# ScalarE work in the attention front: an early Exp table load in the second layer, and the order of the first slot's exponentials against the copy of the transposed maxima

A Trainium2 kernel in raw Bass, reviewed for correctness before it was run.

## The reference

~~~python
import numpy as np
import jax
import jax.numpy as jnp
def _softmax(x, axis=-1):
    return jax.nn.softmax(x, axis=axis)
def _gelu(x):
    return jax.nn.gelu(x, approximate=True)
def _silu(x):
    return jax.nn.silu(x)
def _sigmoid(x):
    return jax.nn.sigmoid(x)
def _layernorm(x, axis=-1, eps=1e-05):
    m = jnp.mean(x, axis=axis, keepdims=True)
    v = jnp.var(x, axis=axis, keepdims=True)
    return (x - m) / jnp.sqrt(v + eps)
def _scatter_add(tgt, idx, src, axis=0):
    return tgt.at[idx].add(src)
def _segment_sum(src, seg, n):
    return jax.ops.segment_sum(src, seg, n)
kernel_name = 'mk_macaron_d2_jaxref_r8_87f0fd'
def setup_inputs(seed: int=0):
    np.random.seed(seed)
    _w = jnp.asarray
    def _L0_attn_setup():
        import jax, jax.numpy as jnp
        import numpy as np
        import math
        D_MODEL = 128
        N_HEADS = 16
        HEAD_DIM = D_MODEL // N_HEADS
        BAND_RADIUS = 2
        BAND_VAL = 0.1
        def _band_mask(S, dtype):
            i = jnp.arange(S)
            band = (jnp.abs(i[:, None] - i[None, :]) <= BAND_RADIUS).astype(dtype) * BAND_VAL
            return band[None, None, :, :]
        key = jax.random.key(seed)
        ks = jax.random.split(key, 12)
        B, S = (4, 256)
        scale = 1.0 / math.sqrt(D_MODEL)
        inp = {'x': jax.random.normal(ks[0], (B, S, D_MODEL), dtype=jnp.float32), 'ocr_context': jax.random.normal(ks[1], (B, S, D_MODEL), dtype=jnp.float32), 'Wq': jax.random.normal(ks[2], (D_MODEL, D_MODEL), dtype=jnp.float32) * scale, 'bq': jnp.zeros((D_MODEL,), dtype=jnp.float32), 'Wk': jax.random.normal(ks[3], (D_MODEL, D_MODEL), dtype=jnp.float32) * scale, 'bk': jnp.zeros((D_MODEL,), dtype=jnp.float32), 'Wv': jax.random.normal(ks[4], (D_MODEL, D_MODEL), dtype=jnp.float32) * scale, 'bv': jnp.zeros((D_MODEL,), dtype=jnp.float32), 'Wo': jax.random.normal(ks[5], (D_MODEL, D_MODEL), dtype=jnp.float32) * scale, 'bo': jnp.zeros((D_MODEL,), dtype=jnp.float32), 'ocr_bias': jax.random.normal(ks[6], (D_MODEL,), dtype=jnp.float32)}
        return inp
    _L0_attn_in = _L0_attn_setup()
    def _L0_ffn_setup():
        import jax, jax.numpy as jnp
        import numpy as np
        D_MODEL = 128
        M = 64
        INNER = 16
        key = jax.random.key(seed)
        ks = jax.random.split(key, 9)
        def init(k, shape, fan_in):
            bound = 1.0 / np.sqrt(fan_in)
            return jax.random.uniform(k, shape, jnp.float32, -bound, bound)
        x = jax.random.normal(ks[0], (16, 512, D_MODEL), dtype=jnp.float32)
        Win = init(ks[1], (D_MODEL, M), D_MODEL)
        bin_ = init(ks[2], (M,), D_MODEL)
        W1 = init(ks[3], (M, INNER), 1)
        b1 = init(ks[4], (M, INNER), 1)
        W2 = init(ks[5], (M, INNER), INNER)
        b2 = init(ks[6], (M,), INNER)
        Wout = init(ks[7], (M, D_MODEL), M)
        bout = init(ks[8], (D_MODEL,), M)
        return {'x': x, 'Win': Win, 'bin_': bin_, 'W1': W1, 'b1': b1, 'W2': W2, 'b2': b2, 'Wout': Wout, 'bout': bout}
    _L0_ffn_in = _L0_ffn_setup()
    def _L1_attn_setup():
        import jax, jax.numpy as jnp
        import numpy as np
        from math import sqrt
        N_HEAD = 16
        W_SCALE = 0.02
        def _reference_tuple_inner(x, W_dq, W_uq, W_dkv, W_uk, W_uv, W_o):
            B, T, C = x.shape
            nh = N_HEAD
            hs = C // nh
            n_kvl = W_dkv.shape[0]
            k_eff = (W_dq.T @ W_uq.T @ W_uk).reshape(nh, hs, n_kvl)
            v_eff = jnp.transpose((W_uv.T @ W_o.T).reshape(n_kvl, nh, hs), (1, 0, 2))
            c_kv = x @ W_dkv.T
            q = x @ W_dq.T @ W_uq.T
            q = q.reshape(B, T, nh, hs)
            q_lat = jnp.einsum('bqhd,hdl->bhql', q, k_eff)
            attn = jnp.einsum('bhql,bkl->bhqk', q_lat, c_kv) / sqrt(hs)
            causal = jnp.tril(jnp.ones((T, T), dtype=bool))
            attn = jnp.where(causal[None, None], attn, -jnp.inf)
            attn = jax.nn.softmax(attn, axis=-1)
            y_lat = jnp.einsum('bhqk,bkl->bhql', attn, c_kv)
            y = jnp.einsum('bhql,hld->bqhd', y_lat, v_eff).reshape(B, T, C)
            return (y, c_kv)
        key = jax.random.key(seed)
        ks = jax.random.split(key, 7)
        B, T, C = (2, 256, 128)
        QL, KVL = (64, 64)
        return {'x': jax.random.normal(ks[0], (B, T, C), dtype=jnp.float32), 'W_dq': jax.random.normal(ks[1], (QL, C), dtype=jnp.float32) * W_SCALE, 'W_uq': jax.random.normal(ks[2], (C, QL), dtype=jnp.float32) * W_SCALE, 'W_dkv': jax.random.normal(ks[3], (KVL, C), dtype=jnp.float32) * W_SCALE, 'W_uk': jax.random.normal(ks[4], (C, KVL), dtype=jnp.float32) * W_SCALE, 'W_uv': jax.random.normal(ks[5], (C, KVL), dtype=jnp.float32) * W_SCALE, 'W_o': jax.random.normal(ks[6], (C, C), dtype=jnp.float32) * W_SCALE}
    _L1_attn_in = _L1_attn_setup()
    def _L1_ffn_setup():
        import jax, jax.numpy as jnp
        import numpy as np
        BLOCK = 16
        _GRID = jnp.array([0.0, 0.5, 1.0, 1.5, 2.0, 3.0, 4.0, 6.0], dtype=jnp.float32)
        _MID = jnp.array([0.25, 0.75, 1.25, 1.75, 2.5, 3.5, 5.0], dtype=jnp.float32)
        def fp4_quant_dequant(x):
            shape = x.shape
            xb = x.reshape(shape[:-1] + (shape[-1] // BLOCK, BLOCK))
            scale = jnp.max(jnp.abs(xb), axis=-1, keepdims=True) / 6.0
            scale = jnp.maximum(scale, jnp.float32(1e-12))
            xn = xb / scale
            idx = jnp.searchsorted(_MID, jnp.abs(xn))
            q = _GRID[idx] * jnp.sign(xn) * scale
            return q.reshape(shape)
        def fp4_linear(x, w):
            xq = fp4_quant_dequant(x)
            wq = fp4_quant_dequant(w)
            return jnp.einsum('bsk,nk->bsn', xq, wq)
        key = jax.random.key(seed)
        k1, k2, k3, k4 = jax.random.split(key, 4)
        H, I = (128, 352)
        x = jax.random.normal(k1, (4, 512, H), dtype=jnp.float32)
        w_gate = jax.random.normal(k2, (I, H), dtype=jnp.float32) * 0.02
        w_up = jax.random.normal(k3, (I, H), dtype=jnp.float32) * 0.02
        w_down = jax.random.normal(k4, (H, I), dtype=jnp.float32) * 0.02
        return {'x': x, 'w_gate': w_gate, 'w_up': w_up, 'w_down': w_down}
    _L1_ffn_in = _L1_ffn_setup()
    _d = {'L0_attn_x': _L0_attn_in['x'], 'L0_attn_ocr_context': _L0_attn_in['ocr_context'], 'L0_attn_Wq': _L0_attn_in['Wq'], 'L0_attn_bq': _L0_attn_in['bq'], 'L0_attn_Wk': _L0_attn_in['Wk'], 'L0_attn_bk': _L0_attn_in['bk'], 'L0_attn_Wv': _L0_attn_in['Wv'], 'L0_attn_bv': _L0_attn_in['bv'], 'L0_attn_Wo': _L0_attn_in['Wo'], 'L0_attn_bo': _L0_attn_in['bo'], 'L0_attn_ocr_bias': _L0_attn_in['ocr_bias'], 'L0_ffn_Win': _L0_ffn_in['Win'], 'L0_ffn_bin_': _L0_ffn_in['bin_'], 'L0_ffn_W1': _L0_ffn_in['W1'], 'L0_ffn_b1': _L0_ffn_in['b1'], 'L0_ffn_W2': _L0_ffn_in['W2'], 'L0_ffn_b2': _L0_ffn_in['b2'], 'L0_ffn_Wout': _L0_ffn_in['Wout'], 'L0_ffn_bout': _L0_ffn_in['bout'], 'L1_attn_W_dq': _L1_attn_in['W_dq'], 'L1_attn_W_uq': _L1_attn_in['W_uq'], 'L1_attn_W_dkv': _L1_attn_in['W_dkv'], 'L1_attn_W_uk': _L1_attn_in['W_uk'], 'L1_attn_W_uv': _L1_attn_in['W_uv'], 'L1_attn_W_o': _L1_attn_in['W_o'], 'L1_ffn_w_gate': _L1_ffn_in['w_gate'], 'L1_ffn_w_up': _L1_ffn_in['w_up'], 'L1_ffn_w_down': _L1_ffn_in['w_down']}
    _x0 = _d['L0_attn_x']
    _d['L0_attn_x'] = jax.random.normal(jax.random.fold_in(jax.random.key(seed), 1), (8, 256, 128), dtype=_x0.dtype)
    del _x0
    return _d
def reference(L0_attn_x, L0_attn_ocr_context, L0_attn_Wq, L0_attn_bq, L0_attn_Wk, L0_attn_bk, L0_attn_Wv, L0_attn_bv, L0_attn_Wo, L0_attn_bo, L0_attn_ocr_bias, L0_ffn_Win, L0_ffn_bin_, L0_ffn_W1, L0_ffn_b1, L0_ffn_W2, L0_ffn_b2, L0_ffn_Wout, L0_ffn_bout, L1_attn_W_dq, L1_attn_W_uq, L1_attn_W_dkv, L1_attn_W_uk, L1_attn_W_uv, L1_attn_W_o, L1_ffn_w_gate, L1_ffn_w_up, L1_ffn_w_down):
    def _L0_attn_ref(x, ocr_context, Wq, bq, Wk, bk, Wv, bv, Wo, bo, ocr_bias):
        import jax, jax.numpy as jnp
        import numpy as np
        import math
        D_MODEL = 128
        N_HEADS = 16
        HEAD_DIM = D_MODEL // N_HEADS
        BAND_RADIUS = 2
        BAND_VAL = 0.1
        def _band_mask(S, dtype):
            i = jnp.arange(S)
            band = (jnp.abs(i[:, None] - i[None, :]) <= BAND_RADIUS).astype(dtype) * BAND_VAL
            return band[None, None, :, :]
        B, S, _ = x.shape
        q = x @ Wq.T + bq + ocr_bias
        k = x @ Wk.T + bk
        v = x @ Wv.T + bv
        q = q.reshape(B, S, N_HEADS, HEAD_DIM).transpose(0, 2, 1, 3)
        k = k.reshape(B, S, N_HEADS, HEAD_DIM).transpose(0, 2, 1, 3)
        v = v.reshape(B, S, N_HEADS, HEAD_DIM).transpose(0, 2, 1, 3)
        scores = jnp.einsum('bhsd,bhtd->bhst', q, k) / math.sqrt(HEAD_DIM)
        scores = scores + _band_mask(S, scores.dtype)
        attn = jax.nn.softmax(scores, axis=-1)
        out = jnp.einsum('bhst,bhtd->bhsd', attn, v)
        out = out.transpose(0, 2, 1, 3).reshape(B, S, D_MODEL)
        return out @ Wo.T + bo
    def _L0_ffn_ref(x, Win, bin_, W1, b1, W2, b2, Wout, bout):
        import jax, jax.numpy as jnp
        import numpy as np
        D_MODEL = 128
        M = 64
        INNER = 16
        s = jnp.einsum('btd,dm->btm', x, Win) + bin_
        h = jax.nn.relu(s[..., None] * W1 + b1)
        g = jnp.einsum('btmh,mh->btm', h, W2) + b2
        out = jnp.einsum('btm,md->btd', g, Wout) + bout
        return out
    def _L1_attn_ref(x, W_dq, W_uq, W_dkv, W_uk, W_uv, W_o):
        import jax, jax.numpy as jnp
        import numpy as np
        from math import sqrt
        N_HEAD = 16
        W_SCALE = 0.02
        def _reference_tuple_inner(x, W_dq, W_uq, W_dkv, W_uk, W_uv, W_o):
            B, T, C = x.shape
            nh = N_HEAD
            hs = C // nh
            n_kvl = W_dkv.shape[0]
            k_eff = (W_dq.T @ W_uq.T @ W_uk).reshape(nh, hs, n_kvl)
            v_eff = jnp.transpose((W_uv.T @ W_o.T).reshape(n_kvl, nh, hs), (1, 0, 2))
            c_kv = x @ W_dkv.T
            q = x @ W_dq.T @ W_uq.T
            q = q.reshape(B, T, nh, hs)
            q_lat = jnp.einsum('bqhd,hdl->bhql', q, k_eff)
            attn = jnp.einsum('bhql,bkl->bhqk', q_lat, c_kv) / sqrt(hs)
            causal = jnp.tril(jnp.ones((T, T), dtype=bool))
            attn = jnp.where(causal[None, None], attn, -jnp.inf)
            attn = jax.nn.softmax(attn, axis=-1)
            y_lat = jnp.einsum('bhqk,bkl->bhql', attn, c_kv)
            y = jnp.einsum('bhql,hld->bqhd', y_lat, v_eff).reshape(B, T, C)
            return (y, c_kv)
        return _reference_tuple_inner(x, W_dq, W_uq, W_dkv, W_uk, W_uv, W_o)[0]
    def _L1_ffn_ref(x, w_gate, w_up, w_down):
        import jax, jax.numpy as jnp
        import numpy as np
        BLOCK = 16
        _GRID = jnp.array([0.0, 0.5, 1.0, 1.5, 2.0, 3.0, 4.0, 6.0], dtype=jnp.float32)
        _MID = jnp.array([0.25, 0.75, 1.25, 1.75, 2.5, 3.5, 5.0], dtype=jnp.float32)
        def fp4_quant_dequant(x):
            shape = x.shape
            xb = x.reshape(shape[:-1] + (shape[-1] // BLOCK, BLOCK))
            scale = jnp.max(jnp.abs(xb), axis=-1, keepdims=True) / 6.0
            scale = jnp.maximum(scale, jnp.float32(1e-12))
            xn = xb / scale
            idx = jnp.searchsorted(_MID, jnp.abs(xn))
            q = _GRID[idx] * jnp.sign(xn) * scale
            return q.reshape(shape)
        def fp4_linear(x, w):
            xq = fp4_quant_dequant(x)
            wq = fp4_quant_dequant(w)
            return jnp.einsum('bsk,nk->bsn', xq, wq)
        gate = fp4_linear(x, w_gate)
        y = fp4_linear(x, w_up)
        h = jax.nn.silu(gate) * y
        return fp4_linear(h, w_down)
    x = L0_attn_x
    x = x + 0.5 * _L0_ffn_ref(_layernorm(x, axis=-1), L0_ffn_Win, L0_ffn_bin_, L0_ffn_W1, L0_ffn_b1, L0_ffn_W2, L0_ffn_b2, L0_ffn_Wout, L0_ffn_bout)
    x = x + _L0_attn_ref(_layernorm(x, axis=-1), L0_attn_ocr_context, L0_attn_Wq, L0_attn_bq, L0_attn_Wk, L0_attn_bk, L0_attn_Wv, L0_attn_bv, L0_attn_Wo, L0_attn_bo, L0_attn_ocr_bias)
    x = x + 0.5 * _L0_ffn_ref(_layernorm(x, axis=-1), L0_ffn_Win, L0_ffn_bin_, L0_ffn_W1, L0_ffn_b1, L0_ffn_W2, L0_ffn_b2, L0_ffn_Wout, L0_ffn_bout)
    x = x + 0.5 * _L1_ffn_ref(_layernorm(x, axis=-1), L1_ffn_w_gate, L1_ffn_w_up, L1_ffn_w_down)
    x = x + _L1_attn_ref(_layernorm(x, axis=-1), L1_attn_W_dq, L1_attn_W_uq, L1_attn_W_dkv, L1_attn_W_uk, L1_attn_W_uv, L1_attn_W_o)
    x = x + 0.5 * _L1_ffn_ref(_layernorm(x, axis=-1), L1_ffn_w_gate, L1_ffn_w_up, L1_ffn_w_down)
    return x
_drawn_inputs = setup_inputs
def setup_inputs(seed=0):
    import zlib
    import numpy as np
    out = dict(_drawn_inputs(seed))
    spreads = {'L0_attn_bq': (0.0, 0.585),
     'L0_attn_bk': (0.0, 0.8),
     'L0_attn_bv': (0.0, 0.1),
     'L0_attn_bo': (0.0, 0.1)}
    factors = {'L0_ffn_bin_': 8.0,
     'L1_attn_W_dq': 8.0,
     'L1_attn_W_uq': 8.0,
     'L1_attn_W_dkv': 8.0,
     'L1_attn_W_uk': 8.0,
     'L1_attn_W_uv': 8.0,
     'L1_attn_W_o': 8.0,
     'L1_ffn_w_gate': 5.845,
     'L1_ffn_w_up': 5.617,
     'L1_ffn_w_down': 5.64}
    for name, (base, spread) in spreads.items():
        noise = np.random.default_rng([zlib.crc32(name.encode()), seed]).standard_normal(out[name].shape)
        drawn = base * np.exp(spread * noise) if base else spread * noise
        out[name] = jnp.asarray(drawn.astype(out[name].dtype))
    for name, factor in factors.items():
        out[name] = (out[name] * factor).astype(out[name].dtype)
    return out
~~~

## The kernel before

This version passed the check below.

Parts that the change does not touch are left out, as marked.

~~~python
import math
import numpy as np
from functools import partial
import concourse.bass as bass
from concourse import mybir
from contextlib import ExitStack
B, S, D = 8, 256, 128
P = 128
H, HD = 16, 8
NT = B * S // P
M, INNER = 64, 16
KVL, QL = 64, 64
FI = 352
BLK = 16
NPART = 3
NCYC = 2 * NPART - 1
NQK = NPART * NPART * HD
NST = NQK + NPART
EPS = 1e-5
BAND = 2
BAND_UNIT = 10.0
BAND_GAIN = math.exp(0.1)
QSCALE = BAND_UNIT / HD ** 0.5
HH = H // 2
NPAIR = INNER // 2
HA = 5
ND = INNER - 2 * HA
NEG = -1e30
ROUND = 1.5 * 2.0 ** 22
EXP_BITS = 0x7F800000
TIE_DOWN = 1.0 - 2.0 ** -22
SIX = 6.0 * (1.0 - 2.0 ** -22)
SQ_SCALE = (0.185 * 2.0 ** 22) ** 0.5
SQ_BIAS = 149.0 * 2.0 ** 15
BPAD = BLK + 1
NBX, NBH = 2 * D // BLK, 2 * FI // BLK
PACKED = [("bin2", 1), ("w1", NPAIR), ("b1", NPAIR), ("w2", NPAIR), ("b2", 1), ("win", 2 * M), ("wout", D), ("bout", D),
# ... lines 38 to 41 left out
PK_FFN = sum(w for _, w in PACKED[:10])
def build(nc, A, out_d):
    f32, bf16, i32 = mybir.dt.float32, mybir.dt.bfloat16, mybir.dt.int32
    ALU, ACT, AX = mybir.AluOpType, mybir.ActivationFunctionType, mybir.AxisListType
    ctx = ExitStack()
    sems = {}
    def sem(name):
        if name not in sems:
            sems[name] = ctx.enter_context(nc.semaphore(name))
        return sems[name]
    with ctx:
        def sb(name, shape, dt=f32):
            return ctx.enter_context(nc.sbuf_tensor(name, shape, dt))
        psum = ctx.enter_context(nc.psum_tensor("psum", [P, 8, 512], f32))
# ... lines 56 to 111 left out
        q_dram = nc.dram_tensor("q_dram", (2, B, NPART, HD, H, S), bf16).ap()
        k_dram = nc.dram_tensor("k_dram", (2, B, NCYC, HD, H, S), bf16).ap()
# ... lines 114 to 138 left out
        fx_q = [sb(f"fx_q{i}", [P, 2 * D]) for i in range(4)]
        sq_bias = sb("sq_bias", [P, 1])
        table = sb("table", [P, 1])
        eps_t = sb("eps_t", [P, 2])
        band_f = xbuf["v"][:, 0:P + 2 * BAND]
# ... lines 144 to 218 left out
        NEARLY = 2
# ... lines 220 to 363 left out
        NSAVE = 16 * 3
        def proj_phase(inst, nu0, tu0, x_ready, entry, q_ready, k_ready, between):
# ... lines 366 to 386 left out
            def act_first(act, u, par, which, tag):
                act.wait_ge(sem(f"p_{tag}ps"), u + 1)
                if not l0:
                    for el in range(2):
                        act.wait_ge(sem(f"p_dram{u % 4}{el}"), NSAVE)
# ... lines 392 to 438 left out
            def act_body(act, k, par, there):
                if there(0):
                    xT_act(act, k + (tu0 - p0), par, "p_vps", k - 1, bx)
                second = k - 1 == p0 and not l0
                if there(1):
                    act_second(act, k - 1, 1 - par, 0, "q")
                if second:
                    act_second(act, k - 1, 1 - par, 1, "k")
                if there(1) and not l0:
                    act_v(act, k - 1)
                if there(0):
                    act_first(act, k, par, 0, "q")
                if there(1) and not second:
                    act_second(act, k - 1, 1 - par, 1, "k")
                if there(0):
# ... lines 454 to 462 left out
            def dve_body(dve, k, par, there):
                if there(1) and not there(0) and l0:
                    dve_v(dve, k - 1)
                if there(0):
# ... lines 467 to 497 left out
        PR = HH // 2
        HEAD = [2 * (t % 4) + t // 4 for t in range(HH)]
        def value_rows(t):
            return t[:].rearrange("p k (n g) (x r) -> p (k n) (g x) r", g=2, x=2)
        MASKED = (3, 4)
        GR = HH // 4
        NSTACK = 16 * 2 * NPART
        NROW = 16
        def attn_phase(inst):
# ... lines 507 to 629 left out
            def pool_mask(pool, qd, slot, p):
# ... lines 631 to 633 left out
                if l0:
# ... lines 635 to 637 left out
                    ins = nc.gpsimd.tensor_tensor(wide, wide, bandw[:].unsqueeze(1).unsqueeze(1).to_broadcast([P, 2, 2, P]), ALU.mult)
                if not l0:
                    nc.gpsimd.tensor_tensor(gate[:, PR * slot + p:PR * slot + p + 1], mhalf[:, 0:1], mhalf[:, 0:1], ALU.add)
                    diag = pexp[p].rearrange("p e (t c) -> p e t c", t=2)[:, :, :, 0:P]
# ... lines 642 to 644 left out
            def dve_mask(dve, p):
# ... lines 646 to 649 left out
                nc.vector.tensor_tensor(wide, wide, bandw[:].unsqueeze(1).unsqueeze(1).to_broadcast([P, 2, 2, P]),
                                        ALU.mult).then_inc(sem("a_mskd"), 1)
            def act_maxT(act, qd, slot):
                act.wait_ge(sem("a_nT"), 4 * qd + (slot + 1))
                wait(act, f"a_row{(slot - 2) % 4}", NROW * (qd + (1 if slot >= 2 else 0)))
                nc.scalar.activation(nmT[slot % 2][:], bank[3][0:NPART * HH * 2, 0:P], ACT.Copy).then_inc(sem("a_nTc"), 1)
            def act_ou(act, qd, slot):
                act.wait_ge(sem("a_pv"), GR * 4 * qd + GR * (slot + 1))
                wait(act, "a_ouT", 4 * qd + (slot - 1))
                nc.scalar.activation(ou[slot % 2][:].rearrange("p t q -> p (t q)"), bank[2][:, 0:S], ACT.Copy).then_inc(sem("a_ou"), 1)
            def act_oT(act, qd, bpar):
                act.wait_ge(sem("a_oT"), 2 * qd + (bpar + 1))
                wait(act, "a_yps", 2 * qd + bpar)
                nc.scalar.activation(oT[:].rearrange("d t q -> d (t q)"), bank[3][:, 0:2 * P], ACT.Copy).then_inc(sem("a_oTc"), 1)
            def dve_max(dve, qd, slot, p):
                if p == 0:
                    wait(dve, "a_n2", 4 * qd + (slot - 1))
                for e in range(2):
                    h = 2 * p + e
                    dve.wait_ge(sem("a_s"), HH * 4 * qd + (HH * slot + h + 1))
                    if l0:
                        nc.vector.tensor_reduce(nm[slot % 2][:, HEAD[h]], bank[e].rearrange("p (t k) -> p t k", t=2), AX.X, ALU.max,
                                                negate=True).then_inc(sem("a_max"), 1)
                    else:
                        nc.vector.tensor_reduce(nm3[slot % 2][:, HEAD[h]], bank[e][:, 0:3 * P].rearrange("p (t k) -> p t k", t=3), AX.X, ALU.max,
                                                negate=True).then_inc(sem("a_max"), 1)
            def dve_causal(dve, qd, slot):
                dve.wait_ge(sem("a_max"), HH * 4 * qd + HH * (slot + 1))
                n = nm3[slot % 2]
                nc.vector.tensor_tensor(n[:, :, 1], n[:, :, 1], n[:, :, 2], ALU.min).then_inc(sem("a_nm"), 1)
            def pool_split(pool, qd, slot):
                u = 4 * qd + slot
                if l0:
                    pool.wait_ge(sem("a_max"), HH * 4 * qd + HH * (slot + 1))
                else:
                    pool.wait_ge(sem("a_nm"), u - (4 * q0 - 1))
                g, m = nc.gpsimd, nm[slot % 2][:] if l0 else nm3[slot % 2][:, :, 0:2]
                b, r, z = nmb[slot % 2], nmr[:].rearrange("p (h t) -> p h t", t=2), zero[:].rearrange("p (h t) -> p h t", t=2)
                hi, mid, lo = (b[:, i].rearrange("p (h t) -> p h t", t=2) for i in range(NPART))
                wait(pool, "a_nT", u - 1)
                g.tensor_tensor(hi, m, z, ALU.add).then_inc(sem("a_n1"), 1)
                pool.wait_ge(sem("a_n1"), u + 1)
                g.tensor_tensor(r, m, hi, ALU.subtract).then_inc(sem("a_n2"), 1)
                pool.wait_ge(sem("a_n2"), u + 1)
                g.tensor_tensor(mid, r, z, ALU.add).then_inc(sem("a_n3"), 1)
                pool.wait_ge(sem("a_n3"), u + 1)
                g.tensor_tensor(lo, r, mid, ALU.subtract).then_inc(sem("a_n4"), 1)
            def dve_norm(dve, qd, slot):
                u = 4 * qd + slot
                dve.wait_ge(sem("a_ouT"), 4 * qd + (slot + 1))
                wait(dve, "a_o", u)
                ps = bank[3][:, 0:2 * P].rearrange("p (t h r) -> p t h r", t=2, h=HH)
                nc.vector.reciprocal(rsum[:], ps[:, :, :, HD:HD + 1]).then_inc(sem("a_rs"), 1)
                dve.wait_ge(sem("a_rs"), u + 1)
                if slot % 2 == 0:
                    if l0:
                        wait(dve, "a_oT", 2 * qd + slot // 2 - 1)
                    else:
                        wait(dve, "a_x", 2 * (qd - q0) + slot // 2 - 1)
                nc.vector.tensor_tensor(o_sb[slot // 2][:, :, heads(slot):heads(slot) + HH], ps[:, :, :, 0:HD],
                                        rsum[:].to_broadcast([P, 2, HH, HD]), ALU.mult).then_inc(sem("a_o"), 1)
            def dve_y(dve, qd, bpar):
                dve.wait_ge(sem("a_yps"), 2 * qd + (bpar + 1))
                xs = tiles(4 * (qd - q0) + 2 * bpar, 2)
                nc.vector.tensor_tensor(xs, bank[3][:, 0:2 * P].rearrange("p (t d) -> p t d", t=2), xs, ALU.add).then_inc(sem("a_y"), 1)
            def pool_x(pool, qd, bpar):
                pool.wait_ge(sem("a_o"), 4 * qd + (2 * bpar + 2))
                xs = tiles(4 * (qd - q0) + 2 * bpar, 2)
                nc.gpsimd.tensor_tensor(xs, xs, o_sb[bpar][:].rearrange("p t h d -> p t (h d)"), ALU.add).then_inc(sem("a_x"), 1)
            def neighbour(qd, slot, by):
                return (qd + (slot + by) // 4, (slot + by) % 4)
            def unit(eng, which, qd, slot, has_prev, has_prev2, has_1, has_2, has_3, extra=lambda point: None):
                extra("begin")
                prev, prev2, n1, n2, n3 = (neighbour(qd, slot, k) for k in (-1, -2, 1, 2, 3))
                done = has_prev and slot % 2 == 0
                late = l0 and has_prev2 and slot % 2 == 1
                db, yb = (prev[0], prev[1] // 2), (prev2[0], prev2[1] // 2)
                if which == "sp":
                    if has_3 and has_prev:
                        sp_stack(eng, *n3)
                    if has_1 and has_prev:
                        sp_rows(eng, *n1)
                final_band = l0 and not has_1
                if which == "pool" and not final_band:
                    pool_mask(eng, qd, slot, 0)
                    pool_mask(eng, qd, slot, 1)
                    extra("mask1")
                    if has_2 and slot % 2 == 0:
                        pool_vb(eng, n2[0], n2[1] // 2)
                    pool_mask(eng, qd, slot, 2)
                    pool_mask(eng, qd, slot, 3)
                    extra("mask3")
                    if has_2:
                        pool_split(eng, *n2)
                    if done and not l0:
                        pool_x(eng, *db)
                if which == "pe":
                    opening = int(not has_prev)
                    if has_2:
                        pe_scores(eng, *n2, 0, opening, 2)
                    if has_prev:
                        pe_shifted(eng, qd, slot, 0)
                    if late:
                        pe_y(eng, *yb)
                    if has_prev:
                        pe_shifted(eng, qd, slot, 1)
                    extra("shifted1")
                    if has_2:
                        pe_scores(eng, *n2, 1, opening, 2)
                    if has_prev:
                        pe_values(eng, *prev, 1)
                    if has_2:
                        pe_scores(eng, *n2, 2, opening, 2)
                    if has_1 and has_prev:
                        pe_maxT(eng, *n1)
                    pe_shifted(eng, qd, slot, 2)
                    pe_idle(eng, opening, 2)
                    pe_shifted(eng, qd, slot, 3)
                    if has_prev:
                        if has_1:
                            eng.wait_ge(sem("a_nTc"), 4 * n1[0] + (n1[1] + 1))
                        pe_ouT(eng, *prev)
                    if has_2:
                        pe_scores(eng, *n2, 3, opening, 2)
                    pe_values(eng, qd, slot, 0)
                    if done and l0:
                        pe_oT(eng, *db)
                if which == "act":
                    if has_prev:
                        act_exp(eng, qd, slot, 0)
                        act_exp(eng, qd, slot, 1)
                    if has_1 and not has_2 and not l0:
                        act_maxT(eng, *n1)
                    if has_prev:
                        act_ou(eng, *prev)
                    if has_1 and has_prev and (has_2 or l0):
                        act_maxT(eng, *n1)
                    extra("maxT")
                    act_exp(eng, qd, slot, 2)
                    act_exp(eng, qd, slot, 3)
                    if done and l0:
                        act_oT(eng, *db)
                if which == "dve":
                    if has_2:
                        dve_max(eng, *n2, 0)
                    if late:
                        dve_y(eng, *yb)
                    if has_2:
                        dve_max(eng, *n2, 1)
                    extra("max1")
                    if has_2:
                        dve_max(eng, *n2, 2)
                    if final_band:
                        dve_mask(eng, 0)
                        dve_mask(eng, 1)
                    if has_prev:
                        dve_norm(eng, *prev)
                    if final_band:
                        dve_mask(eng, 2)
                    if has_2:
                        dve_max(eng, *n2, 3)
                        if not l0:
                            dve_causal(eng, *n2)
                extra("end")
            def saved(sp, c, els=range(2)):
                for e in els:
                    sp.wait_ge(sem(f"p_dram{c}{e}"), NSAVE * (inst + 1))
            def prefetch(eng, which):
                if which == "sp":
                    eng.wait_ge(sem("c_const"), 16 * 3)
                    saved(eng, 0, [0])
                    sp_stack(eng, q0, 0)
                    sp_stack(eng, q0, 1)
                    saved(eng, 0, [1])
                    sp_stack(eng, q0, 2)
            def front(eng, which, slot):
                if l0 and slot == 0 and which in ("pe", "pool"):
                    eng.wait_ge(sem("c_masks"), 1)
                if l0 and slot == 0 and which == "pe":
                    eng.wait_ge(sem("c_ba"), 6)
                if slot == 0:
                    if which == "pool" or which == "pe" and l0:
                        eng.wait_ge(sem("p_v"), 4 * inst + 4)
                if slot == 1 and which == "pe":
                    if not l0:
                        eng.wait_ge(sem("p_v"), 4 * inst + 4)
                    for tag in "qk":
                        eng.wait_ge(sem(f"p_{tag}r"), 4 * inst + 4)
                if which == "pe":
                    for p in range(PR):
                        pe_scores(eng, q0, slot, p, 1)
                        if slot == 1 and p == 1:
                            pe_maxT(eng, q0, 0)
                    if slot == 1:
                        pe_shifted(eng, q0, 0, 0)
                        pe_shifted(eng, q0, 0, 1)
                        pe_maxT(eng, q0, 1)
                if which == "dve":
                    for p in range(PR):
                        dve_max(eng, q0, slot, p)
                    if not l0:
                        dve_causal(eng, q0, slot)
                if which == "sp":
                    sp_rows(eng, q0, slot)
                    if slot == 0:
                        sp_stack(eng, q0, 3)
                if which == "act":
                    if slot == 1:
                        act_exp(eng, q0, 0, 0)
                        act_exp(eng, q0, 0, 1)
                    act_maxT(eng, q0, slot)
                if which == "pool":
                    if slot == 0:
                        pool_vb(eng, q0, 0)
                    pool_split(eng, q0, slot)
            def quad(eng, which, n, beside, loop=lambda qd, slot, point: None, final=lambda slot, point: None):
                if which == "sp" and n < 2:
                    for c in ((1,), (2, 3))[n]:
                        saved(eng, c)
                if n == 0:
                    for slot in range(4):
                        unit(eng, which, q0, slot, slot > 0, slot > 1, True, True, True)
                elif n == 1:
                    if l0:
                        with eng.Fori(q0 + 1, q0 + 3) as i:
                            for slot in range(4):
                                unit(eng, which, i, slot, True, True, True, True, True)
                    else:
                        for i in range(q0 + 1, q0 + 3):
                            for slot in range(4):
                                unit(eng, which, i, slot, True, True, True, True, True, partial(loop, i, slot))
                else:
                    for slot in range(4):
                        beside(slot)
                        unit(eng, which, q0 + 3, slot, True, True, slot < 3, slot < 2, slot < 1, partial(final, slot))
            def back(eng, which, ffn=None):
                if which == "pe":
                    if ffn:
                        ffn["lead"](eng, which, "xT")
                    pe_values(eng, *last_slot, 1)
                    if ffn:
                        ffn["lead"](eng, which, "s")
                    pe_ouT(eng, *last_slot)
                if which == "act":
                    if ffn:
                        ffn["lead"](eng, which, "xT")
                    act_ou(eng, *last_slot)
                    if ffn:
                        ffn["lead"](eng, which, "s")
                if which == "dve":
                    dve_norm(eng, *last_slot)
                if l0:
                    if which == "pe":
                        pe_oT(eng, q0 + 3, 1)
                        pe_y(eng, q0 + 3, 1)
                    if which == "act":
                        act_oT(eng, q0 + 3, 1)
                        if ffn:
                            ffn["lead"](eng, which, "h")
                    if which == "dve":
                        if ffn:
                            ffn["lead"](eng, which, "next")
                        dve_y(eng, q0 + 3, 1)
                elif which == "pool":
                    pool_x(eng, q0 + 3, 1)
            return dict(prefetch=prefetch, front=front, quad=quad, back=back)
        STEPS = 8
        def quant_step(dve, n, src, width, bf, tag, count, par):
            nb = width // BLK
            def blocks(t):
                return t.rearrange("p (b k) -> p b k", k=BLK)
            am, sc, rr, rs = (bf[k][:, 0:nb] for k in ("am", f"sc{par}", "rr", "rs"))
            v, p, t = (bf[k][:, 0:width] for k in "vpt")
            if n == 1:
                wait(dve, f"{tag}s", count - 2)
            if n > 0:
                dve.wait_ge(sem(f"{tag}{n - 1}"), count)
            if n == 0:
                ins = nc.vector.tensor_reduce(am, blocks(src), AX.X, ALU.max, apply_absolute_value=True)
            elif n == 1:
                ins = nc.vector.tensor_scalar(sc, am, 1.0 / 6.0, 1e-12, ALU.mult, ALU.max)
            elif n == 2:
                ins = nc.vector.reciprocal(rr, sc)
            elif n == 3:
                ins = nc.vector.tensor_scalar(rs, rr, TIE_DOWN, None, ALU.mult)
            elif n == 4:
                return
            elif n == 5:
                ins = nc.vector.tensor_scalar(p.bitcast(i32), v.bitcast(i32), EXP_BITS, None, ALU.bitwise_and)
            elif n == 6:
                ins = nc.vector.tensor_scalar(p, p, 1.0, ROUND, ALU.max, ALU.mult)
            else:
                ins = nc.vector.tensor_tensor(t, p, v, ALU.add)
            ins.then_inc(sem(f"{tag}{n}"), 1)
        def quant_v_pool(pool, src, width, bf, tag, count):
            nb = width // BLK
            pool.wait_ge(sem(f"{tag}3"), count)
            nc.gpsimd.tensor_tensor(bf["v"][:, 0:width].rearrange("p (b k) -> p b k", k=BLK), src.rearrange("p (b k) -> p b k", k=BLK),
                                    bf["rs"][:, 0:nb].unsqueeze(2).to_broadcast([P, nb, BLK]), ALU.mult).then_inc(sem(f"{tag}4"), 1)
        def quant_pool(pool, dst, width, bf, tag, count, par, readers):
            nb = width // BLK
            p, t = (bf[k][:, 0:width] for k in "pt")
            pool.wait_ge(sem(f"{tag}7"), count)
            nc.gpsimd.tensor_tensor(t, t, p, ALU.subtract).then_inc(sem(f"{tag}8"), 1)
            pool.wait_ge(sem(f"{tag}8"), count)
            for name, v in readers:
                wait(pool, name, v)
            nc.gpsimd.tensor_tensor(dst.rearrange("p (b k) -> p b k", k=BLK), t.rearrange("p (b k) -> p b k", k=BLK),
                                    bf[f"sc{par}"][:, 0:nb].unsqueeze(2).to_broadcast([P, nb, BLK]), ALU.mult).then_inc(sem(f"{tag}s"), 1)
        KB = (P, P, FI - 2 * P)
        def fp4_phase(inst, nu0, x_ready, entry):
            d0 = 8 * inst
            def blocks(t):
                return t.rearrange("p (b k) -> p b k", k=BLK)
            def spread(t, nb):
                return t.unsqueeze(2).to_broadcast([P, nb, BLK])
            def halves(t):
                return t[:].rearrange("p (t n) -> p t n", t=2)
            late = inst == 1
            GB, UB, TB, OB = (0, 4, 3, 2) if late else (1, 3, 5, 0)
            GROUPED = 6 if late else 0
            def turn(u):
                r = u - d0
                return d0 + (r // 2 if r < GROUPED else r - GROUPED // 2)
            def norm(u):
                r = u - d0
                nu = nu0 + (turn(u) - d0 if late else r // 2)
                return nu, nu % 2, 0 if late else 2 * (r % 2)
            def pad(u, par):
                return xpad[u - d0] if late else xpad[par]
            def x_am(u, par):
                return xam_q[:, (u - d0) * NBX:(u - d0 + 1) * NBX] if late else xbuf[f"am{par}"][:]
            def x_rr(u):
                return xrr_q[:, 0:NBX] if late else xbuf["rr"][:]
            def x_rs(u):
                return xrs_q[:, (u - d0) * NBX:(u - d0 + 1) * NBX] if late else xbuf["rs"][:]
            def xq(u, par):
                return fx_q[(u - d0) % 4] if late else fx_q[par]
            ROUNDED = 3 if late else 0
            def stepped(u):
                return u - d0 >= ROUNDED
            def alone(u):
                return u - d0 >= GROUPED
            hq_flat = [hq[i][:].rearrange("p t n -> p (t n)") for i in range(2)]
            tile_blocks = NBX // 2
            def pe_x_transpose(pe, u, par):
                pe.wait_ge(sem("xo"), u + 1)
                wait(pe, "d_sg", u)
                for t in range(2):
                    last = nc.tensor.transpose(bank[GB + t][:, FI:FI + P], xq(u, par)[:, t * D:(t + 1) * D], ident[:])
                last.then_inc(sem("d_xTps"), 1)
            def pe_gate(pe, u, par):
                pe.wait_ge(sem("d_xT"), u + 1)
                for t in range(2):
                    last = nc.tensor.matmul(bank[GB + t][:, 0:FI], fxT[par][:, t * P:(t + 1) * P], wgT[:], start=True, stop=True)
                last.then_inc(sem("d_gps"), 1)
            def pe_up(pe, u, par):
                wait(pe, "d_h", u)
                for t in range(2):
                    last = nc.tensor.matmul(bank[UB + t][:, 0:FI], fxT[par][:, t * P:(t + 1) * P], wuT[:], start=True, stop=True)
                last.then_inc(sem("d_ups"), 1)
            def pe_o_transpose(pe, u, par):
                pe.wait_ge(sem("ho"), u + 1)
                for c in range(3):
                    if c == 2:
                        pe.wait_ge(sem("d_x"), u + 1)
                    for t in range(2):
                        out = bank[(TB, TB, OB)[c]][0:KB[c], (c % 2) * 2 * P + t * P:(c % 2) * 2 * P + (t + 1) * P]
                        last = nc.tensor.transpose(out, hq[par][:, t, c * P:c * P + KB[c]], ident[:])
                last.then_inc(sem("d_hTps"), 1)
            def pe_o(pe, u, par):
                pe.wait_ge(sem("d_hT"), u + 1)
                for t in range(2):
                    for c in range(3):
                        last = nc.tensor.matmul(bank[OB][:, (2 + t) * P:(3 + t) * P], hT[par][0:KB[c], c, t * P:(t + 1) * P], wdT[0:KB[c], c],
                                                start=(c == 0), stop=(c == 2))
                last.then_inc(sem("d_ops"), 1)
            def act_center(act, u, par):
                nu, lp, o = norm(u)
                act.wait_ge(sem("ln_mv"), nu + 1)
                if not late:
                    wait(act, "xv", u - 1)
                for t in range(2):
                    last = nc.scalar.activation(pad(u, par)[:, t * tile_blocks:(t + 1) * tile_blocks, 0:BLK], blocks(x[:, 2 * (u - d0) + t]),
                                                ACT.Identity, bias=mv[lp][:, o + t, 0:1], scale=-1.0)
                last.then_inc(sem("xcen"), 1)
            def act_scale(act, u, par):
                nu, lp, o = norm(u)
                act.wait_ge(sem("ln_rstd"), nu + 1)
                act.wait_ge(sem("xcen"), turn(u) + 1)
                for t in range(2):
                    xs = pad(u, par)[:, t * tile_blocks:(t + 1) * tile_blocks, 0:BLK]
                    last = nc.scalar.activation(xs, xs, ACT.Copy, scale=rstd[lp][:, o + t:o + t + 1])
                if late or o == 2:
                    last.then_inc(sem("ln_xn"), 1)
                else:
                    last.then_inc(sem("xhalf"), 1)
            def act_x_magic(act, u):
                act.wait_ge(sem("xv"), u + 1)
                wait(act, "xM", u)
                nc.scalar.activation(xbuf["S"][:], xbuf["v"][:], ACT.Square, scale=SQ_SCALE).then_inc(sem("xS"), 1)
                act.wait_ge(sem("xS"), u + 1)
                wait(act, "xq", u)
                nc.scalar.activation(xbuf["M"][:], xbuf["S"][:], ACT.Identity, bias=sq_bias[:, 0:1]).then_inc(sem("xM"), 1)
            def act_x_six(act, u):
                act.wait_ge(sem("xrr"), turn(u) + 1)
                if not late:
                    wait(act, "xv", u)
                nc.scalar.activation(x_rs(u), x_rr(u), ACT.Copy, scale=SIX).then_inc(sem("xrs"), 1)
            def act_h_square(act, u, par):
                act.wait_ge(sem("hv"), u + 1)
# ... lines 1061 to 1075 left out
            def dve_stats(dve, u, par):
                nu, lp, o = norm(u)
                if not late:
                    if o == 0:
                        ln_stats(dve, nu, lp, 2 * (u - d0), 4, x_ready(u - d0))
# ... lines 1081 to 1091 left out
            def pool_rstd(pool, u, par):
                nu, lp, o = norm(u)
                if not late:
                    if o == 0:
                        ln_pool(pool, nu, lp, 4)
# ... lines 1097 to 1234 left out
            def dve_x_scales(dve, u, par):
# ... lines 1236 to 1239 left out
                else:
                    dve.wait_ge(sem("xhalf"), (u - d0) // 2 + 1)
                if not late:
                    wait(dve, "xo", u - 1)
                nc.vector.tensor_reduce(x_am(u, par), pad(u, par)[:], AX.X, ALU.max, apply_absolute_value=True).then_inc(sem("xam"), 1)
# ... lines 1245 to 1324 left out
            def pe_body(pe, k, par, there):
                if there(5) and (k - 5 > d0 or not late):
                    pe_up(pe, k - 5, 1 - par)
                if there(4):
# ... lines 1329 to 1366 left out
            def filling(eng, which, part):
# ... lines 1368 to 1373 left out
                if at == ("act", "first"):
                    nc.scalar.activation(table[:], sq_bias[:], ACT.Silu)
                if at == ("act", "norms"):
                    act_center(eng, d0, 0)
# ... lines 1378 to 1390 left out
        NW = 3
# ... lines 1392 to 1679 left out
        NLOAD = 16 * (2 + 4)
        @block.gpsimd
        def _(pool):
# ... lines 1683 to 1697 left out
            g.memset(eps_t[:], EPS)
            g.memset(sq_bias[:], SQ_BIAS)
            g.memset(hh[:, :, BLK:], 6e-12)
            pool.wait_ge(sem("c_z"), 2)
# ... lines 1702 to 1744 left out
def kernel(**inputs):
# ... lines 1746 to 1751 left out
    A = {k: nc.dram_tensor(f"in_{k}", a.shape, mybir.dt.from_np(a.dtype), kind="ExternalInput").ap() for k, a in host.items()}
    out_d = nc.dram_tensor("out_x", (B, S, D), mybir.dt.float32, kind="ExternalOutput").ap()
# ... lines 1754 to 1756 left out
~~~

## The change

The change shortens the start-up of both attention phases on ScalarE. In the second layer, a one-column dummy activation makes the Exp table set resident at slot 0 of the front, before the first real exponential needs it. In slot 1, the copy of the transposed maxima for slot 1 moves ahead of the second exponential of slot 0. The row DMAs that depend on `a_nTc` can then start one exponential earlier.

~~~diff
--- before.py
+++ after.py
@@ -853,12 +853,15 @@
                     sp_rows(eng, q0, slot)
                     if slot == 0:
                         sp_stack(eng, q0, 3)
                 if which == "act":
+                    if slot == 0 and not l0:
+                        nc.scalar.activation(table[:], sq_bias[:], ACT.Exp)
                     if slot == 1:
                         act_exp(eng, q0, 0, 0)
+                    act_maxT(eng, q0, slot)
+                    if slot == 1:
                         act_exp(eng, q0, 0, 1)
-                    act_maxT(eng, q0, slot)
                 if which == "pool":
                     if slot == 0:
                         pool_vb(eng, q0, 0)
                     pool_split(eng, q0, slot)
~~~

## The check

The check is the build for the chip, then a run in the instruction-level simulator with its race detector on. The run must end, and the outputs must be finite and agree with the reference within bounds. The ways it can end:

A. it passes
B. a data race: two accesses to the same memory (SBUF, PSUM or DRAM) that nothing orders, a PSUM bank conflict among them
C. a semaphore race: a wait that different increments can meet, or an increment or clear that is not ordered with a wait and can change what the wait sees
D. deadlock or hang: instructions wait on each other for ever, whether the build finds the cycle, the simulator stops, or the run times out
E. NaN or inf turns up in an output or on the way
F. wrong values: finite, but they differ from the reference by more than the check allows
G. a read of memory that was never written or still holds another tile's data, or an access out of bounds
H. the build refuses the kernel: no space, an operand or instruction that the hardware rules do not allow, or a check of the builder such as low-precision accumulation
I. the chip stops the program with an error

## The review, before the run

**Order of `act_maxT` and `act_exp`.** In front slot 1 the ScalarE order was exp(0,0), exp(0,1), maxT(1). It is now exp(0,0), maxT(1), exp(0,1). The deadlock question is whether anything leading to `a_nT >= 4*q0 + 2` needs exp(0,1).
- TensorE runs four `pe_scores` with `pe_maxT(q0, 0)` after p == 1, then `pe_shifted(q0, 0, 0)`, `pe_shifted(q0, 0, 1)` and `pe_maxT(q0, 1)`.
- The slot 1 maxima come from `dve_max`, then `dve_causal` in the second layer, then `pool_split`. The shown waits there are `a_s`, `a_max`, `a_nm`, `a_n1` to `a_n3`, `a_nT` and `a_n2`. None is an exponential's semaphore.
- `pe_shifted(q0, 0, 1)` was already issued before `pe_maxT(q0, 1)`, and it produces the input of exp(0,1), so it cannot wait for that exponential. The pair p = 2 follows only in `unit`, after the front.
- Its body is left out, but no cycle appears.

**Counts.** Each `act_maxT` still adds one to `a_nTc`, in slot order 0, 1. The exponentials keep their order 0, 1, 2, 3. Every wait therefore sees the same total as before. The `a_row` wait for slot 1 is on `a_row3` at `NROW * q0`, the earlier phase's total, so it does not need work from this front.

**Buffers of the moved copy.** `act_maxT` reads `bank[3][0:NPART * HH * 2, 0:P]` after `a_nT` and writes `nmT[slot % 2]`. Slot 0 wrote `nmT[0]` and slot 1 writes `nmT[1]`. Exp(0,1) works from the shifted scores into `pexp`, so the two moved instructions share no output. A reader relying on `a_nTc` to imply that exp(0,1) is done would now break. The reader shown, TensorE before `pe_ouT`, uses it for bank 3. The remaining risk lies in omitted lines.

**The dummy activation: ordering.** `table` is `[P, 1]` fp32 and in the visible code only ScalarE writes it, in `filling` with Silu and now here. No visible line reads it. Both writes are in one engine's stream with many waits between. `sq_bias` is set once by `g.memset(sq_bias[:], SQ_BIAS)` and was already read as a bias and as the Silu preload's input. It is initialised and not rewritten in the visible code. Shape and dtype match the existing preload.

**The dummy activation: value.** This is the place that deserves the least trust. `SQ_BIAS = 149.0 * 2.0 ** 15` is 4,882,432. The existing preload, `nc.scalar.activation(table[:], sq_bias[:], ACT.Silu)`, returns about 4,882,432, which is finite.

The new line is `nc.scalar.activation(table[:], sq_bias[:], ACT.Exp)` with no scale or bias. The Trainium skill's page "ScalarE: Activation LUTs" gives the result as func(scale * in + bias), so this evaluates exp(4,882,432). In fp32 exp overflows a little above 88.7. All 128 elements of `table` therefore become +inf in an fp32 evaluation.

The guard is `not l0`, so this runs once, at slot 0 of the second layer's front, and nothing skips it. The infinity reaches no output, since nothing reads `table`. A comparison of outputs alone would pass. A simulator that tests each instruction's result for finiteness would stop here. The kernel otherwise stays finite on purpose, with `NEG = -1e30` as its mask value. An input such as `zero` or `eps_t` would have loaded the same table safely.

**Other points.** The real exponentials' inputs and arithmetic are unchanged, so output values should not move. No new space or PSUM access is introduced. The first layer gets only the reorder.

What remains open is whether the simulator rejects a dead infinity. The check covers values on the way, so rejection is more likely than not.

Chances: A 0.30, B 0.05, C 0.01, D 0.03, E 0.58, F 0.01, G 0.01, H 0.01, I 0.00.

Forecast: E

## The result

The version produced NaN or inf.

~~~text
NonfiniteError: dt.float32@sq_bias_set:[[1, 128], [1, 1]]_acted has 128 nonfinite elements, 100%
~~~

## The repair

A later version passed the same check. Against the failing version:

~~~diff
--- before.py
+++ after.py
@@ -849,19 +849,19 @@
                         dve_max(eng, q0, slot, p)
                     if not l0:
                         dve_causal(eng, q0, slot)
                 if which == "sp":
                     sp_rows(eng, q0, slot)
                     if slot == 0:
                         sp_stack(eng, q0, 3)
                 if which == "act":
                     if slot == 0 and not l0:
-                        nc.scalar.activation(table[:], sq_bias[:], ACT.Exp)
+                        nc.scalar.activation(table[:], mhalf[:, 0:1], ACT.Exp)
                     if slot == 1:
                         act_exp(eng, q0, 0, 0)
                     act_maxT(eng, q0, slot)
                     if slot == 1:
                         act_exp(eng, q0, 0, 1)
                 if which == "pool":
                     if slot == 0:
                         pool_vb(eng, q0, 0)
                     pool_split(eng, q0, slot)
~~~

## Why

**The fault.** One added line causes it:

`nc.scalar.activation(table[:], sq_bias[:], ACT.Exp)`

The input is filled by `g.memset(sq_bias[:], SQ_BIAS)`, and `SQ_BIAS = 149.0 * 2.0 ** 15` is 4,882,432. The call passes neither `scale` nor `bias`, so the function is applied to that number as it stands. In fp32, exp overflows a little above 88.7, so exp(4,882,432) is +inf. Both operands are `[P, 1]` with P = 128, so all 128 partitions get the same infinity.

The tool's message agrees point by point. It names `sq_bias`, carries the suffix `_acted`, and reports "128 nonfinite elements, 100%". That fits the result of an activation applied to `sq_bias`, not a value read from an output tensor. The visible code also applies Silu to `sq_bias`, but that line stood in the earlier version, which passed. Silu of a large positive number is about that number, 4,882,432, which is finite. The same input is therefore harmless under one function and overflows under the other.

The line stands under `if slot == 0 and not l0`, so it belongs to the second layer's attention front and does not run in the first layer. No visible line reads `table`. The simulator objected to the result all the same.

**The repair.** One operand changes: `sq_bias[:]` becomes `mhalf[:, 0:1]`. The activation still uses `ACT.Exp` and still writes `table`, so its purpose as an early load of the Exp table is kept. The repaired version passed, so exp of the new input is finite, and the input counts as written by the time it is read. This is a cure and does not merely silence the check: the infinity is no longer computed. The value of `mhalf` stands in left-out lines. Its name suggests minus one half, but no line above confirms that.

**What has nothing to do with it.** The reorder of `act_maxT(eng, q0, slot)` ahead of `act_exp(eng, q0, 0, 1)` is kept unchanged in the version that passed. It therefore caused neither this failure nor any other that the check detects. The guard and the place of the dummy activation are also unchanged in the repair.

**What the evidence does not settle.** No run shows whether the outputs of the failing version would have been right, because the simulator stopped first. From the code they should be, as nothing visible reads `table`. Whether the early Exp load or the reorder saves time is not shown. Other small finite inputs, such as one column of `eps_t`, or of `zero` if it holds what its name says, should serve as well; that is not run.

## On a chip

Probably no harm: no visible line reads `table`, so a bad value there reaches no output. The Trainium skill, "ScalarE activation tables: per-element evaluation and per-set limits", says an input beyond the high threshold takes a high saturation cubic, but no page gives its value for Exp or says that a non-finite result stops the program. The objection shown comes from the simulator alone; no chip run is shown.

## The review in hindsight

The review named the line and the letter. The deciding step was to put the number into the function: "this evaluates exp(4,882,432). In fp32 exp overflows a little above 88.7." It also compared the existing Silu preload on the same input, which shows that the same input is finite under Silu.

It traced the reorder separately, found no cycle and no changed count, and the repaired version bears this out by keeping the reorder.

It left 0.30 for a pass because it was unsure whether the simulator tests a value that nothing reads. The code could not decide that; the tool message did.

One remark went further than the lines allow. "The kernel otherwise stays finite on purpose, with `NEG = -1e30` as its mask value" reads a use and a purpose from a constant whose uses are left out. The forecast did not depend on it.

## What to carry to other kernels

When a dummy activation is added to load a table, evaluate the function at the actual value of its input, even if nobody reads the result. An input that is safe for one function can overflow under another: 4,882,432 is finite under Silu and overflows under Exp. This simulator rejected a non-finite activation result although no visible line reads it, so check that the dummy input is written before the read and that the function is finite at its value. Judge a reorder in the same change separately; here it was innocent.
